# A change to a kernel

A Trainium2 kernel in Tile. Each change is traced through the code before it is run; then its result is given, and at the end why.

## The inputs

From the reference program:

~~~python
kernel_name = 'mk_flamingo_gated_d4_seqx_r4_d1a5c8'
~~~

The reference program's inputs, by name, type and shape:

~~~text
x: float32 [2, 1024, 256]
ctx_1024: float32 [2, 64, 256]
fside_BxS2_0: float32 [2, 64]
mask_BxSxS2_ik1: int32 [2, 1024, 64]
g_xattn: float32 [4]
g_ffn: float32 [4]
L0_xattn_Wq: float32 [256, 256]
L0_xattn_Wk: float32 [256, 256]
L0_xattn_Wv: float32 [256, 256]
L0_xattn_Wo: float32 [256, 256]
L0_ffn_Wg: float32 [8, 256]
L0_ffn_W1: float32 [8, 256, 1024]
L0_ffn_b1: float32 [8, 1024]
L0_ffn_W2: float32 [8, 1024, 256]
L0_ffn_b2: float32 [8, 256]
L1_xattn_Wq: float32 [256, 256]
L1_xattn_Wk: float32 [256, 256]
L1_xattn_Wv: float32 [256, 256]
L1_xattn_Wo: float32 [256, 256]
L1_ffn_ln1_w: float32 [256]
L1_ffn_ln2_w: float32 [256]
L1_ffn_Wq: float32 [256, 256]
L1_ffn_bq: float32 [256]
L1_ffn_Wk: float32 [256, 64]
L1_ffn_bk: float32 [64]
L1_ffn_Wv: float32 [256, 64]
L1_ffn_bv: float32 [64]
L1_ffn_qn_w: float32 [16]
L1_ffn_kn_w: float32 [16]
L1_ffn_Wg: float32 [16, 16]
L1_ffn_bg: float32 [16]
L1_ffn_Wo: float32 [256, 256]
L1_ffn_bo: float32 [256]
L1_ffn_Wr: float32 [256, 8]
L1_ffn_br: float32 [8]
L1_ffn_W1: float32 [8, 256, 1024]
L1_ffn_b1: float32 [8, 1024]
L1_ffn_W2: float32 [8, 512, 256]
L1_ffn_b2: float32 [8, 256]
L2_xattn_Wq: float32 [256, 256]
L2_xattn_bq: float32 [256]
L2_xattn_Wk: float32 [256, 256]
L2_xattn_bk: float32 [256]
L2_xattn_Wv: float32 [256, 256]
L2_xattn_bv: float32 [256]
L2_ffn_weight_q: int8 [256, 256]
L2_ffn_weight_scale: float32 [256]
L2_ffn_bias: float32 [256]
L3_xattn_ln_media_w: float32 [256]
L3_xattn_ln_media_b: float32 [256]
L3_xattn_ln_lat_w: float32 [256]
L3_xattn_ln_lat_b: float32 [256]
L3_xattn_Wq: float32 [256, 512]
L3_xattn_Wk: float32 [256, 512]
L3_xattn_Wv: float32 [256, 512]
L3_xattn_Wout: float32 [512, 256]
L3_ffn_gate_w: float32 [16, 256]
L3_ffn_w1: float32 [16, 128, 256]
L3_ffn_w2: float32 [16, 256, 128]
L3_ffn_sfc1: float32 [512, 256]
L3_ffn_sfc2: float32 [512, 256]
L3_ffn_sfc3: float32 [256, 512]
~~~

## The kernel

This version passes the check below. Parts that the changes do not touch are left out, as marked.

~~~python
from contextlib import ExitStack
from functools import partial
import numpy as np
import concourse.bass as bass
import concourse.tile as tile
from concourse import mybir
from concourse.bass import ts
from concourse.masks import make_causal_mask, make_identity, make_upper_triangular
F32 = mybir.dt.float32
BF16 = mybir.dt.bfloat16
F32R = mybir.dt.float32r
I32 = mybir.dt.int32
# ... lines 13 to 16 left out
P = 128
B, S, D = 2, 1024, 256
T = B * S
NT = T // P
# ... lines 21 to 23 left out
NG = T // 512
# ... lines 25 to 33 left out
class Net:
# ... lines 35 to 39 left out
        self.psum = None
# ... lines 41 to 73 left out
        self.psum = self.psum_stack.enter_context(
            self.tc.tile_pool(
                name="psum", bufs=1, space=bass.MemoryType.PSUM, reuse_waits="tile"
            )
        )
# ... lines 79 to 83 left out
        return self.psum.tile([P, 1024], F32, tag="A", name=name, bufs=self.npA)
# ... lines 85 to 445 left out
    def ctx_attn(self, pool, kbd, vblk, queries, extra, wo, gate, some=None, then=(), take=None):
# ... lines 447 to 493 left out
        with tc.manual_schedule(engines={mybir.EngineType.PE}):
# ... lines 495 to 497 left out
            for n in range(last):
# ... lines 499 to 501 left out
                if r == 1 and g + 1 < NG:
                    turn(g + 1)
                if r == 2 and g + 1 < NG:
                    project(g + 1)
                    if g + 2 < NG:
# ... lines 507 to 583 left out
    def l0(self, back):
# ... lines 585 to 718 left out
        def take(g):
            for u in range(2):
                y4 = back.tile([P, 4, D], F32, tag="y4", name="y4", bufs=3)
                self.after(
                    nc.sync.dma_start(
                        out=y4,
# ... lines 725 to 730 left out
                for t in range(4):
                    i = 4 * g + t
                    nc.vector.scalar_tensor_tensor(
                        self.x[i], y4[:, t, :], keep[:, u * NT + i : u * NT + i + 1], self.x[i],
# ... lines 735 to 1333 left out
    def l1_experts(self, ln2, oh, hbuf, way):
# ... lines 1335 to 1338 left out
        with ExitStack() as es:
# ... lines 1340 to 1430 left out
            most = NT + E1 // 2 - 1
            n = nc.values_load(used[0:1, 0:1], min_val=NT, max_val=NS)
            with tc.manual_schedule(engines={mybir.EngineType.PE}):
                tiles(0, most)
                with tc.If(n > most):
                    tiles(most, NS)
        def take(g):
            y4 = way.tile([P, 4, D], F32, tag="y4", name="y4", bufs=4)
            self.after(
                nc.sync.dma_start(
                    out=y4, in_=ybuf[g * 512 : (g + 1) * 512, :].rearrange("(n p) d -> p n d", p=P)
# ... lines 1442 to 1444 left out
            for t in range(4):
                self.add_gated(4 * g + t, y4[:, t, :], 5)
# ... lines 1447 to 1789 left out
    def l3_ffn(self, w):
        nc, tc = self.nc, self.tc
        SC = S3 // P
        with ExitStack() as es:
# ... lines 1794 to 1819 left out
            def shared():
                for g in range(NG):
                    hT = pool.tile([P, SC, 512], F32, tag="hT", name="hT", bufs=2)
                    for f in range(SC):
                        p = self.psA("h")
                        for u, n in enumerate(("s1", "s2")):
                            for k in range(DC):
                                nc.tensor.matmul(
                                    p[:, ts(u, 512)], w[n][:, k, ts(f, P)], xT[:, k, ts(g, 512)],
                                    start=k == 0, stop=k == DC - 1,
                                )
                                if k < DC - 1 or not u:
                                    yield
                        s = pool.tile([P, 512], F32, tag="s", name="s", bufs=3)
                        nc.scalar.activation(s, p[:, :512], AF.Silu)
                        nc.vector.tensor_tensor(hT[:, f, :], s, p[:, 512:], ALU.mult)
                        yield
                    for t in range(4):
                        y = self.ps("y")
                        for e in range(SC):
                            nc.tensor.matmul(
                                y[:, :D], hT[:, e, ts(t, P)], w["s3"][:, e, :],
                                start=e == 0, stop=e == SC - 1,
                            )
                            if e == SC // 2 - 1:
                                yield
                        self.add_gated(4 * g + t, y[:, :D], 7)
                        yield
            rest = shared()
            def pieces(n):
                for _ in range(n):
                    next(rest, None)
            es.enter_context(tc.manual_schedule(engines={mybir.EngineType.PE}))
            with tc.tile_pool(name="l3r", bufs=1) as rp:
                rev = self.countdown(rp, E3)
                oh = rp.tile([P, 2 * NT, E3], F32, tag="oh", name="oh")
                m1 = rp.tile([P, NT], F32, tag="m1", name="m1")
                nc.vector.tensor_copy(m1, self.first_max(rp, l, rev, oh[:, :NT, :]))
                nc.vector.scalar_tensor_tensor(l, oh[:, :NT, :], -3.0e38, l, ALU.mult, ALU.add)
                m2 = self.first_max(rp, l, rev, oh[:, NT:, :])
                w1, w2 = w12[:, 0, :], w12[:, 1, :]
                nc.vector.tensor_tensor(w2, m2, m1, ALU.subtract)
                nc.scalar.activation(w2, w2, AF.Exp)
                nc.vector.tensor_scalar(w1, w2, 1.0, None, ALU.add)
                nc.vector.reciprocal(w1, w1)
                nc.vector.tensor_tensor(w2, w2, w1, ALU.mult)
                nc.vector.tensor_scalar(w12, w12, self.tg[:, 7:8], None, ALU.mult)
                order = self.sort_tiles(rp, oh, NS, T, lambda k: pieces((10, 28)[k]))
                for o, v in zip((gi, si, ei, used), order):
                    nc.vector.tensor_copy(o, v)
                pieces(4)
            pool = es.enter_context(tc.tile_pool(name="l3t", bufs=1))
            def gather(s):
                xg = pool.tile([P, D], F32, tag="xg", name="xg", bufs=8)
                nc.gpsimd.indirect_dma_start(
                    out=xg, out_offset=None, in_=hbuf[:, :],
                    in_offset=bass.IndirectOffsetOnAxis(ap=gi[:, s : s + 1], axis=0),
                )
                e = nc.scalar.value_load(ei[0:1, s : s + 1], min_val=0, max_val=E3 - 1)
                w1e = pool.tile([P, DC, H3], F32, tag="w1e", name="w1e", bufs=4)
                nc.scalar.copy(w1e, w["w1"][:, :, bass.ds(e * H3, H3)])
                return s, xg, w1e
            def turn(s, xg, w1e):
                t = self.ps("xt")
                for c in range(DC):
                    nc.tensor.transpose(t[:, ts(c, P)], xg[:, ts(c, P)], self.ident)
                xgT = pool.tile([P, DC, P], F32, tag="xgT", name="xgT", bufs=3)
                nc.vector.tensor_copy(xgT.rearrange("p c q -> p (c q)"), t[:, :D])
                return s, xgT, w1e
            def up(s, xgT, w1e):
                p = self.ps("up")
                for k in range(DC):
                    nc.tensor.matmul(
                        p[:, :P], w1e[:, k, :], xgT[:, k, :],
                        start=k == 0, stop=k == DC - 1,
                    )
                hT = pool.tile([P, P], F32, tag="hT1", name="hT1", bufs=3)
                nc.scalar.activation(hT, p[:, :P], AF.Silu)
                return s, hT
            def down(s, hT):
                e = nc.tensor.value_load(ei[0:1, s : s + 1], min_val=0, max_val=E3 - 1)
                y = self.ps("y")
                nc.tensor.matmul(y[:, :D], hT, w2e[:, bass.ds(e * D, D)], start=True, stop=True)
# ... lines 1903 to 1909 stand in the diff
            stay = lambda *v: v
# ... lines 1911 to 1922 stand in the diff
                            in_=ybuf[u * T + g * 512 : u * T + (g + 1) * 512, :].rearrange(
                                "(n p) d -> p n d", p=P
                            ),
                        ),
                        wrote,
                    )
                    for t in range(4):
                        i = 4 * g + t
                        nc.vector.scalar_tensor_tensor(
# ... lines 1932 to 1940 stand in the diff
        stacks = []
        def back():
            stacks.append(ExitStack())
            return stacks[-1].enter_context(tc.tile_pool(name=f"back{len(stacks)}", bufs=1))
        take = net.l0(back())
        take = net.l1(take, stacks[0].close, back)
        with tc.tile_pool(name="l3w", bufs=1, side="right") as pool:
            late = []
# ... lines 1949 to 1955 stand in the diff
        return c(np.asarray(v).reshape(-1, P).T)
    r = {
        "x": i["x"].reshape(T, D),
        "ctx": i["ctx_1024"].reshape(B * L, D),
        "ctxT": np.repeat(i["ctx_1024"].transpose(2, 0, 1)[:, :, None, :], 2, 2).reshape(D, B * 2 * L),
        "mask": i["mask_BxSxS2_ik1"].reshape(T, L),
        "bias_rows": i["fside_BxS2_0"],
        "g_xattn": i["g_xattn"],
        "g_ffn": i["g_ffn"],
        "head_mask": np.repeat(np.eye(8, dtype=np.float32), 16, 0),
        "spread": np.zeros((P, DC, 2, 4, 2, 16), np.float32),
    }
    for k in range(P):
        j, h, ch, head = k // 32, k // 4 % 2, k // 2 % 2, k % 2
        if k % 32 < 8:
            r["spread"][k, ch, h, j, head] = 1.0
    r["spread"] = r["spread"].reshape(P, -1)
    for layer, names in (("L0", "qkvo"), ("L1", "qkvo"), ("L2", "qkv")):
        for k in names:
            r[f"{layer}_xattn_W{k}T"] = i[f"{layer}_xattn_W{k}"].T
    r["L0_ffn_WgT"] = i["L0_ffn_Wg"].T
    r["L0_ffn_b1"] = chunks(i["L0_ffn_b1"])
    for k in ("L0_ffn_W1", "L0_ffn_W2", "L0_ffn_b2", "L1_ffn_Wo", "L1_ffn_bo", "L1_ffn_Wr", "L1_ffn_br",
              "L1_ffn_W1", "L1_ffn_W2", "L2_xattn_bv", "L2_ffn_weight_scale", "L2_ffn_bias",
              "L3_xattn_Wq", "L3_xattn_Wk", "L3_xattn_Wv", "L3_xattn_Wout"):
        r[k] = i[k]
    r["L1_ffn_ln1_w"] = chunks(i["L1_ffn_ln1_w"])
    r["L1_ffn_ln2_w"] = chunks(i["L1_ffn_ln2_w"])
    r["L1_ffn_Wqkv"] = np.concatenate([i[f"L1_ffn_W{k}"] for k in "qkv"], 1)
    r["L1_ffn_bqkv"] = np.concatenate([i[f"L1_ffn_b{k}"] for k in "qkv"])
    for k in "qk":
        r[f"L1_ffn_{k}n_w"] = np.tile(i[f"L1_ffn_{k}n_w"], NKV)
    wg = np.zeros((P, P), np.float32)
    for k in range(P // HD):
        wg[k * HD : (k + 1) * HD, k * HD : (k + 1) * HD] = i["L1_ffn_Wg"]
    r["L1_ffn_WgBD"] = wg
    r["L1_ffn_bg"] = np.tile(i["L1_ffn_bg"], P // HD)[:, None]
    r["L1_ffn_b12"] = np.concatenate([i["L1_ffn_b1"], i["L1_ffn_b2"]], 1)
    inv = np.float32(1.0) / np.float32(10000.0) ** (np.arange(0, HD, 2, dtype=np.float32) / np.float32(HD))
    ang = np.arange(S, dtype=np.float32)[:, None] * inv[None, :].astype(np.float32)
    cos, sin = np.cos(ang), np.sin(ang)
    r["rope"] = np.stack([np.concatenate([cos, cos], 1), np.concatenate([-sin, sin], 1)]).astype(np.float32)
    r["L2_xattn_bq"] = chunks(i["L2_xattn_bq"])
    r["L2_xattn_bk"] = chunks(i["L2_xattn_bk"])
    r["L2_ffn_weight_qT"] = c(i["L2_ffn_weight_q"].T).view(np.int32)
    r["L3_xattn_ln"] = np.stack(
        [chunks(i[f"L3_xattn_ln_{k}"]) for k in ("media_w", "media_b", "lat_w", "lat_b")], 1
    )
    r["L3_ffn_gate_wT"] = i["L3_ffn_gate_w"].T
    r["L3_ffn_w1T"] = i["L3_ffn_w1"].reshape(E3 * H3, D).T
    r["L3_ffn_w2T"] = i["L3_ffn_w2"].transpose(0, 2, 1)
    for k in (1, 2, 3):
        r[f"L3_ffn_sfc{k}T"] = i[f"L3_ffn_sfc{k}"].T
    return {k: c(v) for k, v in r.items()}
def program(shapes):
    import concourse.bacc as bacc
    nc = bacc.Bacc("TRN2", target_bir_lowering=False, num_devices=1)
    a = {
        k: nc.dram_tensor(f"in_{k}_dram", shape, mybir.dt.from_np(dtype), kind="ExternalInput").ap()
        for k, (shape, dtype) in shapes.items()
    }
    out = nc.dram_tensor("out_0_dram", (T, D), F32, kind="ExternalOutput").ap()
    with tile.TileContext(nc) as tc:
        build(tc, a, out)
    return nc
def kernel(**inputs):
    from concourse.bass_utils import run_bass_kernel_spmd as run
    arrays = arrange({k: np.asarray(v) for k, v in inputs.items()})
    nc = program({k: (v.shape, v.dtype) for k, v in arrays.items()})
    r = run(nc, [{f"in_{k}_dram": v for k, v in arrays.items()}], core_ids=[0])
    return r.results[0]["out_0_dram"].reshape(B, S, D)
~~~

## The check

Each version is built for the chip and then run in the instruction-level simulator with its race detector on. The run must end, and the outputs must be finite and agree with the reference within bounds. A version can fail by a data race, a semaphore race, a deadlock, NaN or inf, wrong values, a read of memory that it has not written, or a refusal by the build. The simulator fills memory that was never written with NaN and refuses most reads of bytes that still belong to an earlier tile. Tile gives a tile its slot at its first write; tiles of one tag take their slots in the order in which the code first writes them, while other ready work may be reordered; a deadlock over slots is found when the kernel is built.

## Change 1, to the kernel above

~~~diff
--- before.py
+++ after.py
@@ -1903,7 +1903,7 @@
                 yo = pool.tile([P, D], F32, tag="yo", name="yo", bufs=6)
                 nc.vector.tensor_copy(yo, y[:, :D])
                 self.scattered(ybuf[:, :], si[:, s : s + 1], yo, wrote)
-                pieces(2 if s % 5 < 2 else 1)
+                pieces(s % 4 < 3)
                 return ()
             wrote = []
             w2e = w["w2"].rearrange("p e d -> p (e d)")
@@ -1911,12 +1911,12 @@
             most = 2 * NT + E3 // 2 - 1
             n = nc.values_load(used[0:1, 0:1], min_val=2 * NT, max_val=NS)
             self.overlapped([(s,) for s in range(most)], gather, stay, stay, turn, up, down)
-            pieces(96)
             with tc.If(n > most):
                 self.overlapped([(s,) for s in range(most, NS)], gather, stay, stay, turn, up, down)
             for g in range(NG):
+                pieces(24 if g == NG - 1 else 0)
                 for u in range(2):
-                    y4 = pool.tile([P, 4, D], F32, tag="y4", name="y4", bufs=4)
+                    y4 = pool.tile([P, 4, D], F32, tag="y4", name="y4", bufs=6)
                     self.after(
                         nc.sync.dma_start(
                             out=y4,
@@ -1932,9 +1932,8 @@
                             self.x[i], y4[:, t, :], w12[:, u, i : i + 1], self.x[i],
                             ALU.mult, ALU.add,
                         )
-    def store(self):
-        for i in range(NT):
-            self.nc.sync.dma_start(out=self.out[ts(i, P), :], in_=self.x[i])
+                for i in range(4 * g, 4 * g + 4):
+                    nc.scalar.dma_start(out=self.out[ts(i, P), :], in_=self.x[i])
 def build(tc, a, out):
     with ExitStack() as ctx:
         net = Net(ctx, tc, a, out)
@@ -1949,7 +1948,6 @@
             w = net.l3_weights(pool, late)
             net.l2_l3_xattn(late, take, stacks[1].close)
             net.l3_ffn(w)
-        net.store()
 def arrange(i):
     c = np.ascontiguousarray
     def chunks(v):
~~~

### Trace

1. The hunks, in order.
- Hunk 1: `down` pulls `pieces(s % 4 < 3)` steps of the generator `rest` instead of 2 or 1. It touches the tags `hT`, `s`, PSUM tags `A` and `ps("y")`, and `self.x`.
- Hunk 2: `pieces(96)` before `tc.If(n > most)` goes. `pieces(24 if g == NG - 1 else 0)` opens each trip of the final loop. `y4` goes from `bufs=4` to 6.
- Hunk 3: `store` goes. Each trip g stores `self.x[4g..4g+3]` to `self.out` through `nc.scalar.dma_start`.
- Hunk 4: the call `net.store()` goes.

2. Constants. T = 2048, NT = 16, NG = 4. The lines with S3, E3, NS, DC and `overlapped` are left out. `t[:, :D]` filled by `ts(c, P)` chunks gives DC = 2.

3. Steps of `shared()` per group. Per f: (u0,k0), (u0,k1) and (u1,k0) yield. (u1,k1) does not, and one yield follows `tensor_tensor`, so 4 steps. Per t: one yield at `e == SC // 2 - 1` and one after `add_gated`, so 2 steps. A group is 4·SC + 8 steps. SC = 2 gives 64 in all, SC = 4 gives 96, SC = 8 gives 160. The drain `pieces(96)` equals the SC = 4 total, and the new 24 equals one group at SC = 4. SC itself is not printed.

4. Steps pulled before the `If`. `sort_tiles` takes `pieces((10, 28)[k])`, 38 if it calls both k once, and `pieces(4)` brings that to 42. `most = 32 + E3 // 2 - 1`. `range(True)` runs once and `range(False)` not at all, so the operand is legal. s = 0,1,2 pull one each, s = 3 none.
- E3 = 8: most = 35, pulls 24 + 3 = 27, total 69.
- E3 = 16: most = 39, pulls 27 + 3 = 30, total 72.
- E3 = 32: most = 47, pulls 33 + 3 = 36, total 78.
The old rate at most = 39 pulls 39 + 16 = 55, total 97, enough for all 96 before the `If`. The new total of 72 is exactly three groups of 24. These counts fit SC = 4, E3 = 16, and group 3 is then untouched when the `If` opens.

5. Does `down` still pull inside the `If`? The branch runs `self.overlapped([(s,) for s in range(most, NS)], gather, stay, stay, turn, up, down)` with the same `down`, whose last lines include `pieces(s % 4 < 3)`. Python traces the body whatever n turns out to be. In the old code `pieces(96)` made sure that `rest` was empty, so `next(rest, None)` emitted nothing there. That guard is removed. With 2·NT tiles and up to E3 − 1 partial ones, NS is near 47 or 48. s = 39 pulls 0, s = 40,41,42 pull 3, s = 43 pulls 0, s = 44,45,46 pull 3, s = 47 pulls 0. Six steps of group 3 land in the conditional block.

6. What those six steps hold. Step 73 allocates `hT` for g = 3 and `p = self.psA("h")` for f = 0. Steps 73 to 75 are three matmuls. Step 76 is the fourth matmul, the Silu and `tensor_tensor(hT[:, f, :], s, p[:, 512:], ALU.mult)` for f = 0. Steps 77 and 78 are both `s1` matmuls into `p[:, :512]` for f = 1. Everything else comes from `pieces(24)` at g = 3, after the block: the `s2` matmuls, `activation(s, p[:, :512], AF.Silu)` for f = 1, and `matmul(y[:, :D], hT[:, e, ts(t, P)], ...)` from e = 0.

7. Is the branch taken? n counts the sorted tiles, from 32 up to NS. The same split appears in `l1_experts`, with `most` set near the typical count and the `If` holding the tail. Each expert adds about half a tile of padding, so n centres near 32 + 8 = 40 against most = 39, and the input values are not printed. If n ≤ most, the block is skipped. The reads of `hT[:, 0, :]` and of f = 1's `p[:, :512]` then meet bytes that this tile never wrote, since the slots last held group 1's `hT` and an earlier `p`. The simulator refuses such a read. If n > most, the values are complete, though two tiles are first written inside the block and used outside it. How the builder treats that, the Trainium skill does not say.

8. Order of the stores. `add_gated(4 * g + t, y[:, :D], 7)` for tiles 12 to 15 is traced by `pieces(24)` before the g = 3 stores. 18 steps remain and 24 cover them. Tiles 0 to 11 finished by step 72. Each store follows both u updates of `self.x[i]` in the trace, and Tile orders it after them. A plain fp32 copy from the ACT queue is HWDGE, legal by the Trainium skill, "DMA: Bandwidth & Descriptors". All 16 row blocks are named once.

9. `y4` grows by 2 × 4 KiB = 8 KiB per partition. The pool total cannot be formed from the printed lines. The `wrote` waits in `self.after` are unchanged.

10. Weighing. The move of group 3's first shared-expert steps into the conditional block follows from the lower rate in `down` together with the removed `pieces(96)`. A skipped branch leaves `hT[:, 0, :]` and half of `p` unwritten, and they are read after it on every schedule. A build refusal is possible but not shown. A pass needs n > most. The forecast is a read of unwritten or stale tile bytes.

Verdict before the run: it reads memory that it has not written, or goes out of bounds (chance of passing: 24 in 100).

### Result

The version read memory that it had not written, or went out of bounds.

~~~text
RuntimeError: Attempt to read data for psum tensor h_17712 (id: 2119) accessed memory that's potentially conflicting with
  - h_16874 (line 84, 
~~~

## Trying a fix

Steps 5 to 7 found it: `h_17712` is likely the `psA` tile that `pieces` first writes inside the skipped `If` and that later steps read, over bytes of the older `h_16874` from line 84. The repair keeps the steps of the generator outside the block.

~~~diff
--- before.py
+++ after.py
@@ -1847,7 +1847,10 @@
                         yield
             rest = shared()
+            done = [0]
+            group = 2 * DC * SC + 8
             def pieces(n):
                 for _ in range(n):
                     next(rest, None)
+                    done[0] += 1
             es.enter_context(tc.manual_schedule(engines={mybir.EngineType.PE}))
             with tc.tile_pool(name="l3r", bufs=1) as rp:
@@ -1904,5 +1907,5 @@
                 nc.vector.tensor_copy(yo, y[:, :D])
                 self.scattered(ybuf[:, :], si[:, s : s + 1], yo, wrote)
-                pieces(s % 4 < 3)
+                pieces(s < most and s % 4 < 3)
                 return ()
             wrote = []
@@ -1912,8 +1915,9 @@
             n = nc.values_load(used[0:1, 0:1], min_val=2 * NT, max_val=NS)
             self.overlapped([(s,) for s in range(most)], gather, stay, stay, turn, up, down)
+            pieces(-done[0] % group)
             with tc.If(n > most):
                 self.overlapped([(s,) for s in range(most, NS)], gather, stay, stay, turn, up, down)
             for g in range(NG):
-                pieces(24 if g == NG - 1 else 0)
+                pieces((g + 1) * group - done[0])
                 for u in range(2):
                     y4 = pool.tile([P, 4, D], F32, tag="y4", name="y4", bufs=6)
~~~

No step is pulled for s at or above `most`, and the top-up ends a group before the `If`, so no tile of `shared` straddles it. The count then completes group g before its stores, whatever SC and E3 are; at SC = 4 and 72 pulls it again leaves 24. The added lines allocate nothing. The remaining risk is a slot order among `hT`, `s` and `y4`, or a fault that the first one hid. Chance of passing: 86 in 100.

The patched version passed the check.

The run confirms that pulling no step under `tc.If` closes the fault; the patched version was not run on a chip. This is a cure that gives up only the steps pulled inside the block. The top-up and the `done` count are not proven: at the inferred 72 steps they pull 0 before the block and 24 at g = 3, where change 1 also called `pieces(24)`, with 18 steps left. SC, E3 and that 72 rest on left-out lines.

## Why change 1 failed

Work that both paths need must not be traced only inside the conditional block. The rule comes from the code; before the change, an emptied `rest` protected these lines.

A chip would be harmed whenever n ≤ most (not run): by the Trainium skill, "PSUM — Partial Sum Buffer", PSUM keeps old data until it is overwritten, so tiles 12 to 15 would get values computed from stale data.

The trace in hindsight. Step 7 was false in one detail, on the trace's own counts: `pool` is rebound to `l3t` after 42 generator steps, so groups 2 and 3 take `hT` from the new pool, and group 3's slot did not last hold group 1's `hT`. The bytes of `hT[:, 0, :]` stay unwritten by group 3's tile all the same. Steps 5 and 6 decided the case and hold.

SC = 4, E3 = 16, NS and the two `sort_tiles` calls (steps 3 to 5) rested on left-out lines. Step 7's "near 32 + 8 = 40" was a guess.

The first result settles that the build accepts tiles first written inside the block and that `y4` with `bufs=6` fits. It implies n ≤ most, and shows that the PSUM read was met before any refusal over `hT[:, 0, :]`. The patched version's pass shows that the stores in each trip and the larger `y4` were not at fault.

To carry over. When a change removes or moves the drain of an instruction-emitting generator, count the steps left when each `tc.If` opens and check whether a function called inside the block still advances it. Steps traced there vanish when the branch is skipped.
